# A change to a kernel

A Trainium2 kernel in raw Bass. Each change is traced through the code before it is run; then its result is given, and at the end why.

## The inputs

The reference program's inputs, by name, type and shape:

~~~text
x: float32 [16, 100, 512]
ctx_2048: float32 [16, 361, 512]
mask_BxS2_bk0: bool [16, 361]
g_xattn: float32 [1]
g_ffn: float32 [1]
L0_xattn_norm_w: float32 [512]
L0_xattn_wq: float32 [512, 512]
L0_xattn_wk: float32 [512, 512]
L0_xattn_wv: float32 [512, 512]
L0_xattn_wo: float32 [512, 512]
L0_xattn_wg: float32 [512, 512]
L0_ffn_gate_up_packed: int32 [2816, 64]
L0_ffn_gate_up_scales: float16 [4, 2816]
L0_ffn_down_packed: int32 [512, 176]
L0_ffn_down_scales: float16 [11, 512]
~~~

## The kernel

This version passes the check below. Parts that the changes do not touch are left out, as marked.

~~~python
from contextlib import ExitStack
import numpy as np
import concourse.bass as bass
from concourse import mybir
F32, F32R, BF16, F16 = mybir.dt.float32, mybir.dt.float32r, mybir.dt.bfloat16, mybir.dt.float16
I32, I16, U8 = mybir.dt.int32, mybir.dt.int16, mybir.dt.uint8
ALU = mybir.AluOpType
ACT = mybir.ActivationFunctionType
AXIS_X = mybir.AxisListType.X
B, L, D = 16, 100, 512
M = 361
HEADS, HD = 16, 32
KT = D // 128
NB = 4
# ... lines 15 to 17 left out
HPG = HEADS // HG
TAIL = 96
# ... lines 20 to 24 left out
VW = HD + 2
HALF = D // 2
# ... lines 27 to 30 left out
TG = 320
# ... lines 32 to 40 left out
UP_PIECES, DOWN_PIECES = KINDS.count("u") * (GROUPS - 1), KINDS.count("d") * (GROUPS - 1)
LEFT = [sum(1 if k == "u" else 2 for k in KINDS[:q]) for q in range(len(KINDS) + 1)]
LN_EPS, RMS_EPS = 1e-5, 1e-6
def build(nc, x, ctx_tail, ctx_full, mask, mask_tail, g_xattn, g_ffn, norm_w, wq, wk, wv, wo, wg,
          packed, gu_scales, dn_scales, identity, shifts, x1_dram, gu_dram, dn_dram, out):
    es = ExitStack()
    with es:
        def sem(name):
            return es.enter_context(nc.semaphore(name))
# ... lines 50 to 55 left out
        normw = sb(es, "normw", [128, KT], F32)
# ... lines 57 to 67 left out
        W, raw = {}, {}
        def weight(name):
            hi = sb(phase_a, f"{name}_hi", [128, KT, D], F32R)
            with ExitStack() as arrival:
                raw[name] = sb(arrival, f"{name}_raw", [128, KT, D], F32)
            W[name] = [hi, sb(phase_a, f"{name}_lo", [128, KT, D], F32R)]
# ... lines 74 to 79 stand in the diff
        scale_a = sb(phase_a, "scale_a", [128, 2 * D], F16)
        left = [sb(phase_a, f"left{s}", [128, 2 * D], F32R) for s in range(2)]
        weight("wq")
        weight("wk")
        ctxT = [sb(phase_a, f"ctxT_{half}", [128, KT, KC], F32R) for half in ("hi", "lo")]
        weight("wg")
# ... lines 86 to 99 left out
        weight("wo")
        xa = sb(phase_a, "xa", [L, 2, D], F32)
# ... lines 102 to 104 left out
        gate = [sb(phase_a, f"gate{b}", [L, D], F32) for b in range(NB)]
# ... lines 106 to 110 left out
        def down_tiles(tiles):
            for c in tiles:
                wdn[c] = [sb(phase_b, f"wdn{c}_{half}", [128, D], F32R) for half in ("hi", "lo")]
# ... lines 114 to 119 left out
        mn = [sb(phase_b, f"mn{m}", [128, D], F32) for m in range(3)]
        xb = sb(phase_b, "xb", [128, 3, D], F32)
        xr = [sb(phase_b, "xr0", [128, D], F32)]
# ... lines 123 to 125 left out
        yo = [sb(phase_b, "yo0", [128, D], F32)]
# ... lines 127 to 133 left out
        xr.append(sb(phase_b, "xr1", [128, D], F32))
# ... lines 135 to 144 left out
        yo.append(sb(phase_b, "yo1", [128, D], F32))
# ... lines 146 to 148 left out
        FLAGS = bank[7]
        s_ident = sem("identity_loaded")
        s_shift, s_scales = sem("shifts_loaded"), sem("gate_up_scales_loaded")
        s_mask = sem("mask_loaded")
        s_normw = sem("norm_w_loaded")
        s_gates = sem("gate_scalars_loaded")
        s_w = {name: sem(f"{name}_loaded") for name in ("wq", "wk", "wv", "wg", "wo")}
        s_x = [sem(f"x_loaded{b}") for b in range(NB)]
        s_x1st = [sem(f"x1_stored{b}") for b in range(NB)]
        s_ctx, s_mraw = sem("ctx_loaded"), sem("tail_mask_loaded")
        s_whole = {name: sem(f"{name}_hi_done") for name in s_w}
        s_split = {name: sem(f"{name}_split") for name in s_w}
        s_setup = sem("dve_setup")
        s_tanh = sem("gates_tanh")
# ... lines 163 to 202 left out
        HI, LO = 0, 1
# ... lines 204 to 226 left out
        def ring(first, count):
            return slice(first % RING, first % RING + count)
# ... lines 229 to 239 left out
        PASSES = ((HI, HI), (HI, LO), (LO, HI))
# ... lines 241 to 247 left out
        def product_lo_last(out_ap, lhs, rhs, tiles, wait_hi, wait_lo):
            wait_hi()
            for t in range(tiles):
                for p, a in enumerate((HI, LO)):
                    nc.tensor.matmul(out_ap, lhs(a, t), rhs(HI, t), start=t == 0 and p == 0, stop=False)
            last = None
            for t in range(tiles):
                wait_lo(t)
                last = nc.tensor.matmul(out_ap, lhs(HI, t), rhs(LO, t), start=False, stop=t == tiles - 1)
            return last
        HEAD = ["X0", "X1", "X2", "X3", "Q0", "K0"]
        BESIDE = {0: ["Q1", "B0"], 1: ["K1", "T3", "B1"], 2: ["O0"], 3: ["O1", "B2"], 4: ["Q2", "O2"], 5: ["O3", "K2", "T0"],
                  6: ["G0"], 7: ["Q3", "G1"], 8: ["K3", "X0"], 9: ["T1", "G2", "X1"], 10: ["G3", "X2"], 11: ["X3", "K0"],
                  12: ["Q0"], 13: ["T2", "A0"], 14: ["A1"], 15: ["A2"]}
        LOOP_FROM, AHEAD, SCORES_AT = 6, 2, 2
# ... lines 263 to 269 left out
        SPLIT_JOBS = [n for n in CYCLE if n[0] in "XQKABT"]
# ... lines 271 to 278 left out
        SPLIT_OF_LAST = sum(n[0] == "T" for n in OF_LAST)
        def order(c):
            return {0: FIRST_CYCLE, GROUPS: LAST_CYCLE}.get(c, CYCLE) if isinstance(c, int) else CYCLE
        BANK_OF = dict(G0=0, Q3=2, G1=1, K3=0, X0=3, T1=2, G2=1, X1=0, G3=1, X2=0, X3=2, K0=1, Q0=0, T2=2, A0=1, A1=0, A2=2,
# ... lines 283 to 286 left out
        def users(c):
            if not isinstance(c, int) or 0 < c < GROUPS:
# ... lines 289 to 292 left out
        def bank_of(c, name):
            return ({0: BANK_OF_FIRST, GROUPS - 1: BANK_OF_THIRD, GROUPS: BANK_OF_LAST}.get(c, BANK_OF) if isinstance(c, int) else BANK_OF)[name]
        def job_bank(c, name):
            return bank[bank_of(c, name)]
        def split_count(c, name):
            if isinstance(c, int) and c in (0, GROUPS):
                before = len(SPLIT_JOBS) * c - SPLIT_OF_LAST if c else 0
                return before + [n for n in order(c) if n in SPLIT_JOBS].index(name) + 1
# ... lines 301 to 303 left out
        def exists(c, name):
            return not isinstance(c, int) or (1 <= c if name in OF_LAST else 0 <= c < GROUPS)
        def before_in_bank(c, name, number):
            while True:
# ... lines 308 to 312 left out
                if isinstance(c, int) and c < 0:
# ... lines 314 to 317 left out
        def step_ahead(g, i):
            g, i = (g, i + AHEAD) if i + AHEAD < STEPS else (g + 1, i + AHEAD - STEPS)
            return [(g, i)] if not isinstance(g, int) or g < GROUPS else []
        def scores_at(g, i):
# ... lines 322 to 324 left out
            return [(g, hg)] if not isinstance(g, int) or g < GROUPS else []
        def last_step(g, i):
            return (g, i - 1) if i else (g - 1, STEPS - 1)
        def value_cols(name, vh, rows, blk):
            c, half = int(name[1]), "AB".index(name[0])
            cols = slice(HPG * 2 * VW * half, HPG * 2 * VW * (half + 1))
            return vb[vh][rows, c, blk, cols].rearrange("p (h w) -> p h w", w=VW)[:, :, 0:HD]
# ... lines 332 to 334 left out
        FULL_JOBS = [f"V{c}" for c in range(CHUNKS)] + ["X"] + [f"{k}{hg}" for hg in range(HG) for k in "KQT"]
# ... lines 336 to 340 left out
        def _(sp):
# ... lines 342 to 345 left out
                sp.dma_start(xn[:, b, :], x[b]).then_inc(s_x[b], 16)
            sp.dma_start(ident[:, :], identity).then_inc(s_ident, 16)
            sp.dma_start(normw[:, :], norm_w).then_inc(s_normw, 16)
            def load_weight(name, w):
# ... lines 350 to 360 stand in the diff
            sp.dma_start(scale16[:, :], gu_scales).then_inc(s_scales, 16)
            def load_residual(g, b):
                sp.dma_start(xa[:, b % 2, :], x[bass.ds(NB * g + b, 1)].rearrange("o t d -> (o t) d")).then_inc(s_xa[b % 2], 16)
            def load_tokens(g, b):
                sp.wait_ge(s_pj, split_count(g, f"X{b}"))
# ... lines 366 to 383 left out
            def load_piece(g, q):
                sp.dma_start(words[q % 2][:, :], packed[bass.ds(len(KINDS) * g + q, 1), :, :].broadcast_to([4, 32, D]))\
                  .then_inc(s_words[q % 2], 16)
            def load_scales(g, d):
                sp.dma_start(scale[:, :], dn_scales[bass.ds(KINDS.count("d") * g + d, 1), :].broadcast_to([128, 2 * D]))\
                  .then_inc(s_dscale, 16)
            def keep(g, q, r):
                sp.wait_ge(s_left, LEFT[-1] * g + LEFT[q] + r + 1)
                if KINDS[q] == "u":
                    to = gu_dram[bass.ds(KINDS.count("u") * g + KINDS[:q].count("u"), 1), :, :]
                else:
                    to = dn_dram[bass.ds(2 * (KINDS.count("d") * g + KINDS[:q].count("d")) + r, 1), :, :]
                s = (LEFT[q] + r) % 2
                sp.dma_start(to.rearrange("o p c -> (o p) c"), left[s][:, :].bitcast(F32)).then_inc(s_kept[s], 16)
            def behind_decoding(g, q, stage, last):
# ... lines 399 to 403 left out
                if stage == 4 and not (last and "d" not in KINDS[q + 1:]):
                    load_scales(g, KINDS[:q].count("d") + 1)
# ... lines 406 to 412 left out
            def load_down(tiles):
                for c in tiles:
                    for half in range(2):
                        sp.dma_start(wdn[c][half][:, :].bitcast(F32), dn_dram[2 * (c // 2) + half, :, D * (c % 2):D * (c % 2) + D])\
# ... lines 417 to 436 left out
            def cycle(g, last=False):
                for i in range(LOOP_FROM, LOOP_FROM + STEPS):
# ... lines 439 to 442 left out
                    for name in BESIDE[i]:
                        if name[0] == "X" and not last:
# ... lines 445 to 535 left out
        def _(pool):
            nc.gpsimd.memset(halfpow[:, :], -0.5).then_inc(s_pconst, 1)
            nc.gpsimd.memset(ones[:, :], 1.0).then_inc(s_pconst, 1)
            def mask_bias(g):
                wait_apart(pool, s_mraw, 16 * (g + 1))
                if not isinstance(g, int) or g:
                    wait_apart(pool, s_sc, STEPS * g)
                nc.gpsimd.tensor_scalar(mb[:, :], mraw[:, :], 1.0, MASKED, ALU.subtract, ALU.mult).then_inc(s_mb, 1)
            def ctx_lo(g, k):
                pool.wait_ge(s_ctxhi, KT * g + k + 1)
                nc.gpsimd.tensor_tensor(ctxT[LO][:, k, :], ctx_raw[:, k, :], ctxT[HI][:, k, :].bitcast(F32),
                                        ALU.subtract).then_inc(s_ctxlo, 1)
# ... lines 548 to 561 left out
            def weight_lo(name, k):
                pool.wait_ge(s_whole[name], k + 1)
                nc.gpsimd.tensor_tensor(W[name][LO][:, k, :], raw[name][:, k, :], W[name][HI][:, k, :].bitcast(F32), ALU.subtract)\
                  .then_inc(s_split[name], 1)
            nc.gpsimd.memset(vb[HI][:, :, :, :].bitcast(F32), 0.0).then_inc(s_vones, 1)
            nc.gpsimd.memset(vb[LO][:, :, :, :].bitcast(F32), 0.0).then_inc(s_vones, 1)
# ... lines 568 to 570 left out
            for n, (c, first, count, blk) in enumerate((c, *seg) for c in range(CHUNKS) for seg in SEGMENTS[c]):
                wait_apart(pool, s_vones, n + 2)
                nc.gpsimd.memset(vb[HI][first:first + count, c, blk, :].rearrange("p (h w) -> p h w", w=VW)[:, :, HD:HD + 1].bitcast(F32),
                                 1.0).then_inc(s_vones, 1)
            wait_apart(pool, s_vones, VALUES_SET)
            for k in range(KT):
                ctx_lo(0, k)
            mask_bias(0)
# ... lines 579 to 584 stand in the diff
                nc.gpsimd.tensor_tensor(rstd[:, 0:3], var[:, 0:3], halfpow[:, 0:3], ALU.pow).then_inc(s_bpow, 1)
            def hidden_lo(j, t):
                n = FT * j + t
                pool.wait_ge(s_hhi, n + 1)
                cols = ring(TG * j, TG)
                nc.gpsimd.tensor_tensor(hT[t][LO][:, cols], hidden[n % 2][:, :], hT[t][HI][:, cols].bitcast(F32), ALU.subtract)\
# ... lines 591 to 651 left out
        def _(act):
            def weight_hi(name, k):
                if k == 0:
                    act.wait_ge(s_w[name], 16)
                src = raw[name][:, k, :]
                if name in ("wq", "wg"):
                    nc.scalar.activation(W[name][HI][:, k, :], src, ACT.Copy, scale=normw[:, k:k + 1]).then_inc(s_whole[name], 1)
                else:
                    nc.scalar.activation(W[name][HI][:, k, :], src, ACT.Copy).then_inc(s_whole[name], 1)
            def ctx_hi(g, k):
                if k == 0:
                    act.wait_ge(s_ctx, 16 * (g + 1))
                    if not isinstance(g, int) or g:
                        act.wait_ge(s_pj, split_count(g - 1, "K3"))
                nc.scalar.activation(ctxT[HI][:, k, :], ctx_raw[:, k, :], ACT.Copy).then_inc(s_ctxhi, 1)
            def job_hi(c, name):
                n = int(name[1])
                src = job_bank(c, name)
                if name[0] == "G":
                    act.wait_ge(s_g, NB * owner(c, name) + n + 1)
                    if not isinstance(owner(c, name), int) or owner(c, name):
                        act.wait_ge(s_x1st[n], 16 * owner(c, name) + 16)
                    nc.scalar.activation(gate[n][:, :], src[0:L, :], ACT.Tanh, scale=0.5).then_inc(s_gate, 1)
                    return
                act.wait_ge(s_pj, split_count(c, name))
                if name[0] in "AB":
                    for first, count, blk in SEGMENTS[n]:
                        rows = slice(first, first + count)
                        last = nc.scalar.activation(value_cols(name, HI, rows, blk),
                                                    src[rows, 0:HALF].rearrange("p (h d) -> p h d", d=HD), ACT.Copy)
                elif name[0] == "X":
                    last = nc.scalar.activation(xT[HI][:, :, L * n:L * n + L],
                                                src[:, 0:KT * L].rearrange("p (k t) -> p k t", k=KT), ACT.Copy)
                elif name[0] == "Q":
                    last = nc.scalar.activation(qT[HI][:, :], src[:, 0:GT], ACT.Copy, scale=HD ** -0.5)
                elif name[0] == "K":
                    last = nc.scalar.activation(kT[HI][:, :], src[:, 0:KC], ACT.Copy)
                else:
                    last = nc.scalar.activation(oT[HI][:, n, :], src[:, 0:GT], ACT.Copy)
                last.then_inc(s_pjhi, 1)
            def exp_step(g, i):
                n = STEPS * g + i
                act.wait_ge(s_max, n + 1)
                if not isinstance(n, int) or n >= 2:
                    act.wait_ge(s_pt, n - 1)
                for b in range(NB):
                    cols = slice(TAIL * b, TAIL * b + TAIL)
                    last = nc.scalar.activation(probs[i % 2][:, cols], SC[i % HPG][0:L, cols], ACT.Exp, bias=nmax[:, i % 4, b:b + 1])
                last.then_inc(s_exp, 1)
            def probsT_hi(g, i):
                n = STEPS * g + i
                act.wait_ge(s_pt, n + 1)
                if not isinstance(n, int) or n >= 2:
                    act.wait_ge(s_pv, n - 1)
                nc.scalar.activation(pT[i % 2][HI][:, :, :].rearrange("k c t -> k (c t)"), PT[:, 0:CHUNKS * L],
                                     ACT.Copy).then_inc(s_pthi, 1)
            def step(g, i, last=False):
# ... lines 709 to 711 left out
                for job in beside(g, i):
                    if job[1][0] != "O":
                        job_hi(*job)
# ... lines 715 to 726 left out
            act.wait_ge(s_gates, 32)
            nc.scalar.activation(tanhs[:, :], gates[:, :], ACT.Tanh).then_inc(s_tanh, 1)
            act.wait_ge(s_setup, 3)
            act.wait_ge(s_ident, 16)
# ... lines 731 to 750 stand in the diff
                nc.scalar.activation(mT[j % 2][HI][:, :, 128 * m:128 * m + rows],
                                     turned(j, m)[:, 0:KT * rows].rearrange("p (k t) -> p k t", k=KT), ACT.Copy).then_inc(s_mthi, 1)
            def full_hi(b, name):
                act.wait_ge(f_pj, full_count(b, name))
                n = int(name[1:] or 0)
                if name[0] == "V":
                    last = nc.scalar.activation(vb[HI][:, n, 0, :].rearrange("p (h w) -> p h w", w=VW)[:, :, 0:HD],
                                                FJ[:, :].rearrange("p (h d) -> p h d", d=HD), ACT.Copy)
                elif name[0] == "X":
                    last = nc.scalar.activation(xT[HI][:, :, 0:L], FJ[:, 0:KT * L].rearrange("p (k t) -> p k t", k=KT), ACT.Copy)
                elif name[0] == "Q":
                    last = nc.scalar.activation(qT[HI][:, 0:L], FJ[:, 0:L], ACT.Copy, scale=HD ** -0.5)
                elif name[0] == "K":
                    last = nc.scalar.activation(kT[HI][:, :], FJ[:, 0:KC], ACT.Copy)
                else:
                    last = nc.scalar.activation(oT[HI][:, n, 0:L], FJ[:, 0:L], ACT.Copy)
                last.then_inc(f_pjhi, 1)
            def scale_product(j, t, i, k):
# ... lines 769 to 772 left out
                nc.scalar.activation(part[n % 2][i][k][:, :], product_bank(j, t, i, k)[:, 0:TG], ACT.Copy,
                                     scale=scale32[:, t, i, k:k + 1]).then_inc(s_ea, 1)
            def tanh_gate(j, t):
                n = FT * j + t
                act.wait_ge(s_gate_sum, n + 1)
                nc.scalar.activation(tgate[n % 2][:, :], part[n % 2][0][0][:, :], ACT.Tanh, scale=0.5).then_inc(s_tg, 1)
            def hidden_hi(j, t):
# ... lines 780 to 783 left out
                nc.scalar.activation(hT[t][HI][:, ring(TG * j, TG)], hidden[n % 2][:, :], ACT.Copy).then_inc(s_hhi, 1)
# ... lines 785 to 815 left out
            with act.If(tails_do(act)):
                exp_step(0, 0)
                act.wait_ge(s_vones, 2)
                job_hi(0, "A0")
                exp_step(0, 1)
                job_hi(0, "A1")
                job_hi(0, "A2")
                for i in range(LOOP_FROM):
                    step(0, i)
                    for name in ("wg", "wo") if i < KT else ():
                        weight_hi(name, i)
# ... lines 827 to 833 left out
                for part_of in AT_LAST:
                    if part_of == "T3":
                        job_hi(GROUPS, "T3")
                    elif isinstance(part_of, int):
                        ffn_tile(0, part_of)
                rest()
            with act.Else():
                for name in ("wg", "wo"):
                    for k in range(KT):
                        weight_hi(name, k)
                act.wait_ge(s_vones, 2)
                act.wait_ge(s_pjlo, len(HEAD))
                with act.Fori(0, B) as b:
# ... lines 847 to 864 left out
                    nc.scalar.activation(gate[0][:, :], FJ[0:L, :], ACT.Tanh, scale=0.5).then_inc(f_gate, 1)
# ... lines 866 to 874 left out
        def _(dve):
            dve.sem_inc(s_gated, NB)
            nc.vector.memset(mv[:, :, :], 0.0).then_inc(s_setup, 1)
            def weight_lo(name, k):
                dve.wait_ge(s_whole[name], k + 1)
                lo, hi = W[name][LO][:, k, :], W[name][HI][:, k, :].bitcast(F32)
                if name in ("wq", "wg"):
                    last = nc.vector.scalar_tensor_tensor(lo, raw[name][:, k, :], normw[:, k:k + 1], hi, ALU.mult, ALU.subtract)
                else:
                    last = nc.vector.tensor_tensor(lo, raw[name][:, k, :], hi, ALU.subtract)
                last.then_inc(s_split[name], 1)
            def job_lo(c, name):
                n = int(name[1])
                dve.wait_ge(s_pjhi, split_count(c, name))
                src = job_bank(c, name)
                if name[0] in "AB":
                    for first, count, blk in SEGMENTS[n]:
                        rows = slice(first, first + count)
                        last = nc.vector.tensor_tensor(value_cols(name, LO, rows, blk), src[rows, 0:HALF].rearrange("p (h d) -> p h d", d=HD),
                                                       value_cols(name, HI, rows, blk).bitcast(F32), ALU.subtract)
                elif name[0] == "X":
                    last = nc.vector.tensor_tensor(xT[LO][:, :, L * n:L * n + L], src[:, 0:KT * L].rearrange("p (k t) -> p k t", k=KT),
                                                   xT[HI][:, :, L * n:L * n + L].bitcast(F32), ALU.subtract)
                elif name[0] == "Q":
                    last = nc.vector.scalar_tensor_tensor(qT[LO][:, :], src[:, 0:GT], HD ** -0.5, qT[HI][:, :].bitcast(F32),
                                                          ALU.mult, ALU.subtract)
                elif name[0] == "K":
                    last = nc.vector.tensor_tensor(kT[LO][:, :], src[:, 0:KC], kT[HI][:, :].bitcast(F32), ALU.subtract)
                else:
                    last = nc.vector.tensor_tensor(oT[LO][:, n, :], src[:, 0:GT], oT[HI][:, n, :].bitcast(F32), ALU.subtract)
                last.then_inc(s_pjlo, 1)
            def layer_stats(g, b):
# ... lines 907 to 912 left out
                nc.vector.tensor_scalar(var[0:L, b:b + 1], mv[0:L, b, 1:2], 1.0 + RMS_EPS, LN_EPS * RMS_EPS, ALU.mult, ALU.add)\
                  .then_inc(s_ln, 1)
            def normalise(g, b):
                dve.wait_ge(s_pow, NB * g + b + 1)
                nc.vector.tensor_scalar(xn[:, b, :], xn[:, b, :], mv[0:L, b, 0:1], rstd[0:L, b:b + 1], ALU.subtract, ALU.mult)\
                  .then_inc(s_xn, 1)
            def row_max(g, i):
                dve.wait_ge(s_sc, STEPS * g + i + 1)
                nc.vector.tensor_reduce(nmax[:, i % 4, :], SC[i % HPG][0:L, 0:KC].rearrange("t (b k) -> t b k", b=NB),
                                        AXIS_X, ALU.max, negate=True).then_inc(s_max, 1)
            def probsT_lo(g, i):
                dve.wait_ge(s_pthi, STEPS * g + i + 1)
                nc.vector.tensor_tensor(pT[i % 2][LO][:, :, :].rearrange("k c t -> k (c t)"), PT[:, 0:CHUNKS * L],
                                        pT[i % 2][HI][:, :, :].rearrange("k c t -> k (c t)").bitcast(F32), ALU.subtract)\
                  .then_inc(s_ptlo, 1)
            def attn_norm(g, i):
# ... lines 929 to 933 left out
                nc.vector.tensor_tensor(o[hg % 2][:, :, HD * h:HD * h + HD], pv[:, :, 0:HD],
                                        rinv[:, i % 4, :].unsqueeze(2).broadcast_to([L, NB, HD]), ALU.mult).then_inc(s_on, 1)
            def output(g, b):
# ... lines 937 to 939 left out
                nc.vector.scalar_tensor_tensor(gate[b][:, :], gate[b][:, :], 1.0, job_bank(g + 1, f"O{b}")[0:L, :],
                                               ALU.add, ALU.mult).then_inc(s_gated, 1)
                dve.wait_ge(s_gated, NB + n + 1)
                dve.wait_ge(s_xa[b % 2], 32 * g + 16 * (b // 2 + 1))
                nc.vector.scalar_tensor_tensor(gate[b][:, :], gate[b][:, :], coef_a[0:L, bass.ds(n, 1)], xa[:, b % 2, :],
                                               ALU.mult, ALU.add).then_inc(s_x1, 1)
            def step(g, i, last=False, cycle=None):
# ... lines 947 to 952 left out
                if not isinstance(g, int) or g or i:
                    attn_norm(*last_step(g, i))
                for ahead in step_ahead(g, i):
                    row_max(*ahead)
# ... lines 957 to 963 left out
                for c, name in beside(g, i):
                    if name[0] == "O":
                        output(c - 1, int(name[1]))
                    elif name[0] != "G":
                        job_lo(c, name)
# ... lines 969 to 986 left out
                normalise(0, b)
            dve.wait_ge(s_flags, 1)
            nc.vector.tensor_reduce(headmax[:, :], FLAGS[0:1, B:2 * B], AXIS_X, ALU.max).then_inc(s_setup, 1)
            dve.wait_ge(s_setup, 6)
# ... lines 991 to 1004 stand in the diff
            job_lo(0, "K0")
            SIGN, MAGNITUDE = 0x80008000 - (1 << 32), 0x0E000E00
            def decode(g, q, stage):
                n, d = len(KINDS) * g + q, KINDS.count("d") * g + KINDS[:q].count("d")
                word, code = words[q % 2], fp4[:, :]
                down = KINDS[q] == "d"
                if stage == 0:
                    dve.wait_ge(s_words[q % 2], 16 * (len(KINDS) // 2 * g + q // 2 + 1))
                    nc.vector.tensor_scalar(word[:, :], word[:, :], shift[:, 0:1], None, ALU.logical_shift_left).then_inc(s_shifted, 1)
                    if down:
                        dve.wait_ge(s_dscale, 16 * (d + 1))
                        nc.vector.tensor_scalar(scale_a[:, :].bitcast(I16), scale[:, :].bitcast(I16), -2, None,
                                                ALU.bitwise_and).then_inc(s_scale, 1)
                elif stage == 1:
# ... lines 1019 to 1021 left out
                    if down:
                        dve.wait_ge(s_scale, d + 1)
                        nc.vector.tensor_tensor(scale[:, :], scale[:, :], scale_a[:, :], ALU.subtract).then_inc(s_scaleb, 1)
# ... lines 1025 to 1027 left out
                elif stage == 3:
# ... lines 1029 to 1031 left out
                    if down:
                        nc.vector.tensor_tensor(left[m % 2][:, :], code.bitcast(F16), scale_a[:, :], ALU.mult).then_inc(s_left, 1)
                    else:
                        nc.vector.tensor_copy(left[m % 2][:, :], code.bitcast(F16)).then_inc(s_left, 1)
                elif down:
# ... lines 1037 to 1039 left out
                    nc.vector.tensor_tensor(left[m % 2][:, :], code.bitcast(F16), scale[:, :], ALU.mult).then_inc(s_left, 1)
            def scales_cast():
                dve.wait_ge(s_shift, 16)
                dve.wait_ge(s_scales, 16)
                nc.vector.tensor_scalar(scale32[:, :, :, :].rearrange("p t i k -> p (t i k)"), scale16[:, :], FP4_UNIT, None,
                                        ALU.mult).then_inc(s_unit, 1)
# ... lines 1046 to 1059 left out
            def ffn_normalise(j, m):
# ... lines 1061 to 1063 left out
                for g in range(KT):
                    cols = slice(128 * g, 128 * g + 128)
                    last = nc.vector.tensor_scalar(mn[m][0:rows, cols].rearrange("t (e p) -> t p e", e=4),
                                                   xb[0:rows, m, cols].rearrange("t (p e) -> t p e", e=4), mv[0:rows, m, 0:1],
                                                   rstd[0:rows, m:m + 1], ALU.subtract, ALU.mult)
                last.then_inc(s_mn, 1)
            def mT_lo(j, m):
                rows = ROWS[m]
                dve.wait_ge(s_mthi, 3 * j + m + 1)
                nc.vector.tensor_tensor(mT[j % 2][LO][:, :, 128 * m:128 * m + rows],
                                        turned(j, m)[:, 0:KT * rows].rearrange("p (k t) -> p k t", k=KT),
                                        mT[j % 2][HI][:, :, 128 * m:128 * m + rows].bitcast(F32), ALU.subtract).then_inc(s_mtlo, 1)
            def full_lo(b, name):
                dve.wait_ge(f_pjhi, full_count(b, name))
                n = int(name[1:] or 0)
                if name[0] == "V":
                    cols = [vb[half][:, n, 0, :].rearrange("p (h w) -> p h w", w=VW)[:, :, 0:HD] for half in (HI, LO)]
                    last = nc.vector.tensor_tensor(cols[LO], FJ[:, :].rearrange("p (h d) -> p h d", d=HD), cols[HI].bitcast(F32), ALU.subtract)
                elif name[0] == "X":
                    last = nc.vector.tensor_tensor(xT[LO][:, :, 0:L], FJ[:, 0:KT * L].rearrange("p (k t) -> p k t", k=KT),
                                                   xT[HI][:, :, 0:L].bitcast(F32), ALU.subtract)
                elif name[0] == "Q":
                    last = nc.vector.scalar_tensor_tensor(qT[LO][:, 0:L], FJ[:, 0:L], HD ** -0.5, qT[HI][:, 0:L].bitcast(F32),
                                                          ALU.mult, ALU.subtract)
                elif name[0] == "K":
                    last = nc.vector.tensor_tensor(kT[LO][:, :], FJ[:, 0:KC], kT[HI][:, :].bitcast(F32), ALU.subtract)
                else:
                    last = nc.vector.tensor_tensor(oT[LO][:, n, 0:L], FJ[:, 0:L], oT[HI][:, n, 0:L].bitcast(F32), ALU.subtract)
                last.then_inc(f_pjlo, 1)
            def scale_add(j, t, i, k):
# ... lines 1094 to 1097 left out
                nc.vector.scalar_tensor_tensor(onto, product_bank(j, t, i, k)[:, 0:TG], scale32[:, t, i, k:k + 1], onto,
                                               ALU.mult, ALU.add).then_inc(s_ed, 1)
            def gated(j, t):
# ... lines 1101 to 1104 left out
                nc.vector.scalar_tensor_tensor(hidden[n % 2][:, :], tgate[n % 2][:, :], 1.0, part[n % 2][0][0][:, :], ALU.add, ALU.mult)\
                  .then_inc(s_sg, 1)
            def times_up(j, t):
# ... lines 1108 to 1110 left out
                nc.vector.tensor_tensor(hidden[n % 2][:, :], hidden[n % 2][:, :], part[n % 2][1][0][:, :], ALU.mult).then_inc(s_h, 1)
            def mean_square(n):
                slot, rows = n % 2, OTILES[n]
                dve.wait_ge(s_sq, n + 1)
                nc.vector.tensor_scalar(ms[0:rows, slot:slot + 1], ssq[0:rows, slot:slot + 1], 1.0 / D, RMS_EPS * (2 / FP4_UNIT) ** 2,
                                        ALU.mult, ALU.add).then_inc(s_ms, 1)
            def output_tile(n):
                slot, rows = n % 2, OTILES[n]
                dve.wait_ge(s_rr, n + 1)
                nc.vector.tensor_scalar(coef_y[0:rows, slot:slot + 1], rrms[0:rows, slot:slot + 1], tanhs[0:rows, 1:2], None,
                                        ALU.mult).then_inc(s_cy, 1)
                dve.wait_ge(s_cy, n + 1)
                dve.wait_ge(s_xr[slot], 16 * (n // 2 + 1))
                nc.vector.scalar_tensor_tensor(yo[slot][0:rows, :], bank[6 + slot][0:rows, :], coef_y[0:rows, slot:slot + 1],
                                               xr[slot][0:rows, :], ALU.mult, ALU.add).then_inc(s_yo, 1)
# ... lines 1126 to 1145 left out
            def rest():
# ... lines 1147 to 1151 left out
                times_up(FGROUPS - 1, FT - 1)
                for n in tiles_done(FGROUPS, 0):
                    output_tile(n)
                for n in TILES_BESIDE[FGROUPS]:
# ... lines 1156 to 1163 stand in the diff
                    step(0, i)
                    if i < KT:
                        weight_lo("wg", i)
                scales_cast()
# ... lines 1168 to 1174 left out
                for part_of in AT_LAST:
                    if part_of == "H":
                        attn_norm(GROUPS - 1, STEPS - 1)
                    elif part_of == "T3":
                        job_lo(GROUPS, "T3")
                    elif isinstance(part_of, int):
                        ffn_tile(0, part_of)
                    else:
# ... lines 1183 to 1188 stand in the diff
                dve.wait_ge(s_vones, VALUES_SET)
                dve.wait_ge(s_mb, 1)
                for half in range(2):
                    nc.vector.memset(ctxT[half][:, :, M:KC].bitcast(F32), 0.0).then_inc(f_ctx, 1)
# ... lines 1193 to 1196 left out
                with dve.Fori(0, B) as b:
                    dve.wait_ge(f_load, 48 * b + 48)
                    nc.vector.tensor_scalar(mb[:, 0:M], mraw[:, 0:M], 1.0, MASKED, ALU.subtract, ALU.mult).then_inc(f_bias, 1)
# ... lines 1200 to 1203 left out
                    nc.vector.tensor_scalar(var[0:L, 0:1], mv[0:L, 0, 1:2], 1.0 + RMS_EPS, LN_EPS * RMS_EPS, ALU.mult, ALU.add)\
                      .then_inc(f_ln, 1)
                    dve.wait_ge(f_pow, b + 1)
                    nc.vector.tensor_scalar(xn[:, 0, :], xa[:, 0, :], mv[0:L, 0, 0:1], rstd[0:L, 0:1], ALU.subtract, ALU.mult)\
                      .then_inc(f_xn, 1)
                    dve.wait_ge(f_ctxhi, b + 1)
                    for k in range(KT):
                        last = nc.vector.tensor_tensor(ctxT[LO][:, k, 0:M], ctx_raw[:, k, 0:M], ctxT[HI][:, k, 0:M].bitcast(F32),
                                                       ALU.subtract)
# ... lines 1213 to 1215 left out
                    for hg in range(HG):
                        full_lo(b, f"K{hg}")
                        full_lo(b, f"Q{hg}")
                        for h in range(HPG):
# ... lines 1220 to 1223 left out
                            nc.vector.tensor_tensor(pT[0][LO][:, :, :].rearrange("k c t -> k (c t)"), PT[:, 0:CHUNKS * L],
                                                    pT[0][HI][:, :, :].rearrange("k c t -> k (c t)").bitcast(F32), ALU.subtract)\
# ... lines 1226 to 1229 left out
                            nc.vector.tensor_scalar(o[0][:, 0, HD * h:HD * h + HD], PV[0:L, 0:HD], rinv[:, h, 0:1], None, ALU.mult)\
# ... lines 1231 to 1234 left out
                    nc.vector.scalar_tensor_tensor(gate[1][:, :], gate[0][:, :], 1.0, FO[0:L, :], ALU.add, ALU.mult)\
                      .then_inc(f_gated, 1)
                    dve.wait_ge(f_gated, b + 1)
                    nc.vector.scalar_tensor_tensor(xa[:, 0, :], gate[1][:, :], coef_a[0:L, bass.ds(b, 1)], xa[:, 0, :],
                                                   ALU.mult, ALU.add).then_inc(f_x1, 1)
# ... lines 1240 to 1256 left out
        def _(pe):
            def open_bank(c, name, number):
                before = before_in_bank(c, name, number)
                if before is None:
                    return
                c, other = before
# ... lines 1263 to 1271 left out
            def job(c, name):
# ... lines 1273 to 1275 left out
                if name[0] in "AB":
                    cols = slice(HALF * "AB".index(name[0]), HALF * "AB".index(name[0]) + HALF)
                    last = product(dst[:, 0:HALF], lambda a, k: ctxT[a][:, k, CHUNK * n:CHUNK * n + CHUNK],
                                   lambda a, k: W["wv"][a][:, k, cols], KT)
                elif name[0] == "K":
                    weights, context = (lambda a, k: W["wk"][a][:, k, 128 * n:128 * n + 128]), (lambda a, k: ctxT[a][:, k, :])
# ... lines 1282 to 1286 left out
                elif name[0] == "X":
# ... lines 1288 to 1290 left out
                elif name[0] == "Q":
                    weights, tokens = (lambda a, k: W["wq"][a][:, k, 128 * n:128 * n + 128]), (lambda a, k: xT[a][:, k, :])
# ... lines 1293 to 1301 left out
                elif name[0] == "G":
                    last = product(dst[0:L, :], lambda a, k: xT[a][:, k, L * n:L * n + L], lambda a, k: W["wg"][a][:, k, :], KT)
                    last.then_inc(s_g, 1)
                    return
                else:
                    pe.wait_ge(s_pjhi, split_count(c, "T3"))
                    for k in range(KT):
                        for half in (HI, LO):
                            nc.tensor.matmul(dst[0:L, :], oT[HI][:, k, L * n:L * n + L], W["wo"][half][:, k, :],
                                             start=k == 0 and half == HI, stop=False)
                    pe.wait_ge(s_pjlo, split_count(c, "T3"))
                    for k in range(KT):
                        last = nc.tensor.matmul(dst[0:L, :], oT[LO][:, k, L * n:L * n + L], W["wo"][HI][:, k, :],
# ... lines 1315 to 1318 left out
            def scores(g, hg):
# ... lines 1320 to 1327 left out
                for p, (qh, kh) in enumerate(PASSES):
                    if p == 1:
                        pe.wait_ge(s_pjlo, split_count(g, behind))
                    for b in range(NB):
                        keys = slice(TAIL * b, TAIL * b + TAIL)
                        for h in range(HPG):
                            rows = slice(HD * h, HD * h + HD)
# ... lines 1335 to 1339 left out
            def transpose_probs(g, i):
                n = STEPS * g + i
                pe.wait_ge(s_exp, n + 1)
                if not isinstance(n, int) or n:
# ... lines 1344 to 1347 left out
            def attend(g, i):
# ... lines 1349 to 1352 left out
                if not isinstance(n, int) or n:
# ... lines 1354 to 1359 left out
            def step(g, i, last=False):
                transpose_probs(g, i)
                if not isinstance(g, int) or g or i:
                    attend(*last_step(g, i))
                for ahead in scores_at(g, i):
                    scores(*ahead)
                if isinstance(g, int) and (g, i) == (0, 5):
# ... lines 1367 to 1372 stand in the diff
                    transpose_tile(0, TURNED_AT[i])
                if last and i in FIRST_AT:
                    ffn_tile(0, FIRST_AT[i], True)
            pe.wait_ge(s_pconst, 2)
            pe.wait_ge(s_setup, 5)
            nc.tensor.matmul(FLAGS[0:L, 0:2 * B], ones[0:B, :], flagdiag[:, :, :].rearrange("p f b -> p (f b)"), start=True, stop=True)\
              .then_inc(s_flags, 1)
            pe.wait_ge(s_ident, 16)
            for b in range(NB):
# ... lines 1382 to 1388 stand in the diff
                wait_apart(pe, s_mn, 3 * j + m + 1)
                if j == 2 and m == 0:
                    pe.wait_ge(s_mtlo, 6)
                elif j != 1 and (j or m):
# ... lines 1393 to 1410 left out
            def full_job(b, name):
# ... lines 1412 to 1416 left out
                if name[0] == "V":
                    last = product(FJ[:, :], lambda a, k: ctxT[a][:, k, CHUNK * n:CHUNK * n + CHUNK],
                                   lambda a, k: W["wv"][a][:, k, :], KT)
                elif name[0] == "X":
# ... lines 1421 to 1423 left out
                elif name[0] == "Q":
                    last = product(FJ[:, 0:L], lambda a, k: W["wq"][a][:, k, 128 * n:128 * n + 128],
                                   lambda a, k: xT[a][:, k, 0:L], KT)
                elif name[0] == "K":
                    last = product(FJ[:, 0:KC], lambda a, k: W["wk"][a][:, k, 128 * n:128 * n + 128],
# ... lines 1429 to 1433 left out
            def products(j, t, i, beside_attention):
# ... lines 1435 to 1438 left out
                for k in range(KT):
                    open_bank_of(FT * j + t, KT * i + k, beside_attention)
                    for half in (HI, LO):
                        last = nc.tensor.matmul(product_bank(j, t, i, k)[:, 0:TG], wgu[t][:, k, 128 * i:128 * i + 128], mT[j % 2][half][:, k, :],
                                                start=half == HI, stop=half == LO)
                    last.then_inc(s_gu, 1)
            def down(n, c):
                rows, slot = OTILES[n], n % 2
                cols = ring(128 * n, rows)
# ... lines 1448 to 1452 left out
                for p, (a, b) in enumerate(PASSES):
                    last = nc.tensor.matmul(bank[6 + slot][0:rows, :], hT[c][a][:, cols], wdn[c][b][:, :],
# ... lines 1455 to 1475 left out
            with pe.If(tails_do(pe)):
                scores(0, 0)
                pe.wait_ge(s_split["wv"], KT)
                job(0, "A0")
# ... lines 1480 to 1485 stand in the diff
                with pe.Fori(0, GROUPS - 1) as g:
                    for i in range(LOOP_FROM, STEPS):
                        step(g, i)
                    for i in range(LOOP_FROM):
# ... lines 1490 to 1492 left out
                for part_of in AT_LAST:
                    if part_of == "H":
                        attend(GROUPS - 1, STEPS - 1)
                    elif isinstance(part_of, int):
                        ffn_tile(0, part_of, True)
                    else:
# ... lines 1499 to 1506 stand in the diff
                        full_job(b, name)
                    pe.wait_ge(f_bias, b + 2)
                    for hg in range(HG):
                        full_job(b, f"K{hg}")
                        full_job(b, f"Q{hg}")
                        pe.wait_ge(f_pjlo, full_count(b, f"Q{hg}"))
                        for h in range(HPG):
                            rows = slice(HD * h, HD * h + HD)
# ... lines 1515 to 1534 left out
                    product(FJ[0:L, :], lambda a, k: xT[a][:, k, 0:L], lambda a, k: W["wg"][a][:, k, :], KT).then_inc(f_g, 1)
                    product(FO[0:L, :], lambda a, k: oT[a][:, k, 0:L], lambda a, k: W["wo"][a][:, k, :], KT).then_inc(f_o, 1)
# ... lines 1537 to 1542 left out
INPUTS = ("x", "ctx_tail", "ctx_full", "mask", "mask_tail", "g_xattn", "g_ffn", "norm_w", "wq", "wk", "wv", "wo", "wg",
# ... lines 1544 to 1549 left out
def lay_out(inputs):
# ... lines 1551 to 1562 left out
    down = np.ascontiguousarray(a["L0_ffn_down_packed"].T).view(np.int16).reshape(FF // 8, D, 2).transpose(0, 2, 1).reshape(FT, 32, D)
    down = np.pad(down, ((0, 2 * DOWN_PIECES - FT), (0, 0), (0, 0))).reshape(DOWN_PIECES, 2, 32, D).transpose(0, 2, 1, 3).reshape(DOWN_PIECES, 32, 1024)
# ... lines 1565 to 1567 left out
    dn_scales = np.pad(a["L0_ffn_down_scales"], ((0, 2 * DOWN_PIECES - FT), (0, 0))).reshape(DOWN_PIECES, 2 * D)
    shifts = 12 - 4 * (np.arange(128).reshape(128, 1) // 32)
    return {
        "x": a["x"], "ctx_tail": tail, "ctx_full": ctx_t, "mask": keep, "mask_tail": keep[:, M - TAIL:].reshape(GROUPS, KC),
        "g_xattn": a["g_xattn"], "g_ffn": a["g_ffn"], "norm_w": a["L0_xattn_norm_w"].reshape(KT, 128).T,
        **{n: a[f"L0_xattn_{n}"].T for n in ("wq", "wk", "wv", "wo", "wg")},
# ... lines 1574 to 1577 left out
def kernel(**inputs):
# ... lines 1579 to 1587 left out
    args.append(nc.dram_tensor("x1_scratch", (B, L, D), F32, kind="Internal").ap())
    args.append(nc.dram_tensor("gate_up_scratch", (UP_PIECES, 128, 2 * D), F32, kind="Internal").ap())
    args.append(nc.dram_tensor("down_scratch", (2 * DOWN_PIECES, 128, 2 * D), F32, kind="Internal").ap())
    args.append(nc.dram_tensor("out_x", (B, L, D), F32, kind="ExternalOutput").ap())
# ... lines 1592 to 1594 left out
~~~

## The check

Each version is built for the chip and then run in the instruction-level simulator with its race detector on. The run must end, and the outputs must be finite and agree with the reference within bounds. A version can fail by a data race, a semaphore race, a deadlock, NaN or inf, wrong values, a read of memory that it has not written, or a refusal by the build. The simulator fills memory that was never written with NaN and refuses most reads of bytes that still belong to an earlier tile.

## Change 1, to the kernel above

~~~diff
--- before.py
+++ after.py
@@ -74,6 +74,7 @@
         weight("wv")
         ctx_raw = sb(phase_a, "ctx_raw", [128, KT, KC], F32)
         xn = sb(phase_a, "xn", [L, NB, D], F32)
+        FIRST, OTHERS = slice(0, 128), slice(128, D)
         words = [sb(phase_a, f"words{s}", [128, D], I32) for s in range(2)]
         fp4 = sb(phase_a, "fp4", [128, D], I32)
         scale = sb(phase_a, "scale", [128, 2 * D], F16)
@@ -350,11 +351,15 @@
                 sp.dma_start(raw[name][:, :, :], w.rearrange("(k p) n -> p k n", p=128)).then_inc(s_w[name], 16)
             def load_tail_mask(g):
                 sp.dma_start(mraw[:, :], mask_tail[bass.ds(g, 1), :].broadcast_to([128, KC])).then_inc(s_mraw, 16)
-            load_weight("wq", wq)
+            def load_columns(name, w, cols):
+                sp.dma_start(raw[name][:, :, cols], w.rearrange("(k p) n -> p k n", p=128)[:, :, cols]).then_inc(s_w[name], 16)
+            load_columns("wq", wq, FIRST)
             sp.dma_start(ctx_raw[:, :, :], ctx_tail[0]).then_inc(s_ctx, 16)
+            load_columns("wk", wk, FIRST)
             sp.dma_start(mraw[:, :], mask_tail[0:1, :].broadcast_to([128, KC])).then_inc(s_mraw, 16)
-            load_weight("wk", wk)
             load_weight("wv", wv)
+            load_columns("wq", wq, OTHERS)
+            load_columns("wk", wk, OTHERS)
             load_weight("wg", wg)
             load_weight("wo", wo)
             sp.dma_start(shift[:, :], shifts).then_inc(s_shift, 16)
@@ -579,6 +584,10 @@
             for k in (0, 1):
                 weight_lo("wv", k)
             for k in range(KT):
+                pool.wait_ge(s_whole["wk"], k + 2)
+                nc.gpsimd.tensor_tensor(W["wk"][LO][:, k, OTHERS], raw["wk"][:, k, OTHERS], W["wk"][HI][:, k, OTHERS].bitcast(F32), ALU.subtract)\
+                  .then_inc(s_split["wk"], 1)
+            for k in range(KT):
                 weight_lo("wo", k)
             def ffn_rstd(j):
                 pool.wait_ge(s_bln, 3 * j + 3)
@@ -731,20 +740,26 @@
             for f in range(2):
                 nc.scalar.activation(flagdiag[:, f, :], ident[0:B, 0:B], ACT.Copy, scale=flags[:, f:f + 1]).then_inc(s_setup, 1)
             act.wait_ge(s_normw, 16)
+            def queries_hi(cols, count):
+                act.wait_ge(s_w["wq"], count)
+                for k in range(KT):
+                    nc.scalar.activation(W["wq"][HI][:, k, cols], raw["wq"][:, k, cols], ACT.Copy, scale=normw[:, k:k + 1])\
+                      .then_inc(s_whole["wq"], 1)
+            queries_hi(FIRST, 16)
+            for b in range(NB):
+                job_hi(0, f"X{b}")
+            act.wait_ge(s_w["wk"], 16)
+            nc.scalar.activation(W["wk"][HI][:, :, FIRST], raw["wk"][:, :, FIRST], ACT.Copy).then_inc(s_whole["wk"], 1)
             for k in range(KT):
-                weight_hi("wq", k)
-                if k >= 2:
-                    job_hi(0, f"X{k - 2}")
-            for k in range(KT):
-                if k < 2:
-                    job_hi(0, f"X{k + 2}")
                 ctx_hi(0, k)
-            for k in range(KT):
-                weight_hi("wk", k)
+            job_hi(0, "Q0")
             for k in range(KT):
                 weight_hi("wv", k)
-            job_hi(0, "Q0")
             job_hi(0, "K0")
+            queries_hi(OTHERS, 32)
+            act.wait_ge(s_w["wk"], 32)
+            for k in range(KT):
+                nc.scalar.activation(W["wk"][HI][:, k, OTHERS], raw["wk"][:, k, OTHERS], ACT.Copy).then_inc(s_whole["wk"], 1)
             def mT_hi(j, m):
                 act.wait_ge(s_mt, 3 * j + m + 1)
                 rows = ROWS[m]
@@ -991,14 +1006,17 @@
             nc.vector.tensor_scalar(tailsdo[:, :], headmax[:, :], -1.0, 1.0, ALU.mult, ALU.add).then_inc(s_setup, 1)
             dve.wait_ge(s_tanh, 1)
             nc.vector.tensor_scalar(coef_a[0:L, :], FLAGS[0:L, 0:B], tanhs[0:L, 0:1], 0.5, ALU.mult, ALU.mult).then_inc(s_setup, 1)
-            for k in range(KT):
-                weight_lo("wq", k)
-                if k >= 2:
-                    job_lo(0, f"X{k - 2}")
-            for b in (2, 3):
+            def queries_lo(cols, before):
+                for k in range(KT):
+                    dve.wait_ge(s_whole["wq"], before + k + 1)
+                    nc.vector.scalar_tensor_tensor(W["wq"][LO][:, k, cols], raw["wq"][:, k, cols], normw[:, k:k + 1],
+                                                   W["wq"][HI][:, k, cols].bitcast(F32), ALU.mult, ALU.subtract).then_inc(s_split["wq"], 1)
+            queries_lo(FIRST, 0)
+            for b in range(NB):
                 job_lo(0, f"X{b}")
-            for k in range(KT):
-                weight_lo("wk", k)
+            dve.wait_ge(s_whole["wk"], 1)
+            nc.vector.tensor_tensor(W["wk"][LO][:, :, FIRST], raw["wk"][:, :, FIRST], W["wk"][HI][:, :, FIRST].bitcast(F32), ALU.subtract)\
+              .then_inc(s_split["wk"], 1)
             job_lo(0, "Q0")
             for k in (2, 3):
                 weight_lo("wv", k)
@@ -1156,8 +1174,9 @@
                     mean_square(n)
                     output_tile(n)
             with dve.If(tails_do(dve)):
-                for i in range(AHEAD):
-                    row_max(0, i)
+                row_max(0, 0)
+                queries_lo(OTHERS, KT)
+                row_max(0, 1)
                 for c in range(CHUNKS):
                     job_lo(0, f"A{c}")
                 for i in range(LOOP_FROM):
@@ -1183,6 +1202,7 @@
                         output(GROUPS - 1, int(part_of[1]))
                 rest()
             with dve.Else():
+                queries_lo(OTHERS, KT)
                 for k in range(KT):
                     weight_lo("wg", k)
                 dve.wait_ge(s_pjlo, len(HEAD))
@@ -1367,6 +1387,8 @@
                     pe.wait_ge(s_split["wg"], KT)
                 for c, name in beside(g, i):
                     job(c, name)
+                if isinstance(g, int) and (g, i) == (0, 0):
+                    pe.wait_ge(s_split["wk"], 1 + KT)
                 if last and i in TURNED_AT:
                     if i == min(TURNED_AT):
                         pe.wait_ge(s_gate, NB * (GROUPS - 1) + 2)
@@ -1382,7 +1404,7 @@
                 job(0, f"X{b}")
             pe.wait_ge(s_split["wq"], KT)
             job(0, "Q0")
-            pe.wait_ge(s_split["wk"], KT)
+            pe.wait_ge(s_split["wk"], 1)
             job(0, "K0")
             def transpose_tile(j, m):
                 rows = ROWS[m]
@@ -1480,6 +1502,7 @@
                 job(0, "A1")
                 pe.wait_ge(s_vones, VALUES_SET)
                 job(0, "A2")
+                pe.wait_ge(s_split["wq"], 2 * KT)
                 for i in range(LOOP_FROM):
                     step(0, i)
                 pe.wait_ge(s_split["wo"], KT)
@@ -1499,8 +1522,8 @@
                         job(GROUPS, part_of)
                 rest()
             with pe.Else():
-                for name in ("wv", "wg", "wo"):
-                    pe.wait_ge(s_split[name], KT)
+                for name, parts in (("wq", 2 * KT), ("wk", 1 + KT), ("wv", KT), ("wg", KT), ("wo", KT)):
+                    pe.wait_ge(s_split[name], parts)
                 pe.wait_ge(s_pjlo, len(HEAD))
                 with pe.Fori(0, B) as b:
                     for name in FULL_JOBS[0:CHUNKS + 1]:
~~~

### Trace

**1. Hunks, in order.**
- Host: slices `FIRST` = 0:128 and `OTHERS` = 128:512.
- SP: the whole loads of `wq` and `wk` become two column loads each, and all increments go to `s_w["wq"]` and `s_w["wk"]`.
- Pool: four subtractions on `wk` `OTHERS`, waiting `s_whole["wk"]` 2..5 and incrementing `s_split["wk"]`.
- ACT: `queries_hi(FIRST, 16)`, X0..X3, one `wk` FIRST copy, ctx, Q0, wv, K0, then `queries_hi(OTHERS, 32)` and four `wk` OTHERS copies.
- DVE: `queries_lo(FIRST, 0)`, X0..X3, one `wk` FIRST subtraction. In both branches it later runs `queries_lo(OTHERS, KT)`.
- PE: K0 waits `s_split["wk"]` 1. In the tail branch `s_split["wq"]` 8 comes before step 0 and `s_split["wk"]` 5 at the end of step (0,0). The Else branch waits full counts.

**2. Columns and KT.** D is 512, so KT = 4. FIRST is 128 wide and OTHERS 384. Job Q0 reads `128 * n:128 * n + 128` with n = 0, columns 0..127, and K0 the same. Both use only FIRST columns. Q1 and K1 read 128..255, which are OTHERS.

**3. Bytes under `raw` and `lo`.** In `weight`, `raw[name]` belongs to `arrival`, which closes before `lo` is allocated with the same shape, so `lo` probably lies over `raw`. Could the second load overwrite a finished `lo`? The first `lo` writes touch columns 0..127 and the OTHERS load writes 128..511, so the columns are disjoint. Each subtraction writes the same elements of `raw` that it reads, as the whole-row form did. Pool writes `wk` `lo` OTHERS for chunk k only after ACT has made its `hi` (`s_whole["wk"]` at k + 2). ACT increments once for FIRST and four times for OTHERS, so chunk 0 is the 2nd and chunk 3 the 5th.

**4. `s_split["wk"]`, two incrementing engines.** DVE adds 1 for FIRST and Pool adds 4. Can PE's `pe.wait_ge(s_split["wk"], 1)` be met by Pool? Pool's first increment needs `s_whole["wk"]` at 2, and that comes from ACT after `job_hi(0, "K0")`. That job waits `s_pj` from PE's K0, which itself follows the wait for 1. Pool's increment therefore depends on that wait having passed, leaving only DVE's increment to meet it. The later wait for 5 takes the sum of all increments, so their order is immaterial.

**5. `s_split["wq"]` and `s_whole["wq"]`.** DVE alone increments the former: 1..4 for FIRST, 5..8 for OTHERS. PE waits 4 before Q0 and 8 before step 0, where Q1 is first read. `queries_lo(OTHERS, KT)` waits `s_whole["wq"]` at 5..8, exactly ACT's second four. The last trip, k = 3, waits 8.

**6. Deadlock through the new order.** PE: X0..X3, Q0 after split 4, K0 after `wk` split 1. ACT supplies `wq` FIRST, X0..X3, `wk` FIRST, then ctx `hi`, with nothing in front that needs K0. Its Q0 copy needs PE's Q0, which needs DVE's X `lo` and `wq` `lo`, all earlier on DVE. DVE's Q0 follows `wk` FIRST, which ACT issues before Q0. ACT's wv precedes its K0, and DVE takes wv chunks 2 and 3 before K0; Pool takes 0 and 1.
In the branch, DVE runs `row_max(0, 0)`, then the OTHERS queries, whose ACT writes lie before ACT's branch. PE's `scores(0, 0)` needs Q0 and K0, and none of the OTHERS columns. PE's wait for `wq` 8 comes after A0..A2 on PE, and DVE reaches its last OTHERS subtraction without needing A. No cycle appears in the printed lines. The lines inside `scores` and `open_bank` are left out.

**7. K1 and the `wk` wait.** BESIDE puts K1 in step 1, and the new wait for 5 stands at the end of step (0,0), after Q1 and B0. Step 1 is issued after it. The Else branch waits `("wq", 8)`, `("wk", 5)` and the rest before its loop, while DVE performs `queries_lo(OTHERS, KT)` there too. Pool's four subtractions stand before the branch code shown.

**8. Operand legality.** The ACT copy over `[:, :, FIRST]` is a three-dimensional SBUF pattern with partitions in dim 0. The Pool subtraction uses SBUF operands only. DVE's inputs are SBUF at one start partition. None of these meets a stated limit.

**9. `s_w["wq"]`, two DMAs.** SP issues, without a wait between them:
`load_columns("wq", wq, FIRST)`, ctx, `load_columns("wk", wk, FIRST)`, mraw, wv, `load_columns("wq", wq, OTHERS)`, `load_columns("wk", wk, OTHERS)`.
Each `load_columns` ends in `.then_inc(s_w[name], 16)`. ACT's first wait is `act.wait_ge(s_w["wq"], count)` with count 16. What keeps the OTHERS load from contributing to that 16? It would need SP to wait for the FIRST load before issuing OTHERS, and the diff shows no such wait in the run of load lines.

Can FIFO on SP close it? No. The Trainium skill's DMA page says that completion is not FIFO per issuing engine: a DMA is spread over up to 16 engines, each posting its own +1. It warns that with two DMAs in flight on one semaphore, a wait for the first 16 can pass before the first has fully landed.

By hand: the row dim is 128 partitions, so k = 16 for each load. Suppose 15 engines have posted for FIRST and one engine has already run on to its OTHERS share: 15 + 1 = 16 and the wait passes. ACT then reads `raw["wq"][:, 0, 0:128]` on partitions whose engine has not delivered.

**10. `s_w["wk"]`.** `act.wait_ge(s_w["wk"], 16)` guards the FIRST copy, and both `wk` loads are on SP's queue before any wait on either. This is the same fault. The waits for 32 are sound, since both loads must be complete.

**11. Contrast within the kernel.** `s_gates` is waited at 32, its printed wait asking for more than one load's 16. `s_x` has one semaphore per batch of a group. The old `s_w` carried one load each, so 16 was its full count. The change alone makes 16 a partial count.

**12. Weighing.** The jobs, the columns and the split counts hold. What remains is a wait for 16 that increments of two unordered DMAs can meet, on `s_w["wq"]` first and then `s_w["wk"]`. A stale read of `raw` would follow from that same wait, so the semaphore race ranks first. It does not depend on timing for a detector that examines which increments can satisfy a wait. The forecast is a semaphore race at ACT's first wait on `s_w["wq"]`. The doubt is whether the detector treats loads of one queue as ordered.

Verdict before the run: it fails with a semaphore race (chance of passing: 13 in 100).

### Result

The version failed with a semaphore race.

~~~text
SemaphoreRace: Activation (I-1768) waits for semaphore $106 wq_loaded >= 16, which can be met by SP (I-61) (incremented it to 16) and also by SP (I-66) (incremented it to 32): on hardware the wait may pass after either.
~~~

## Trying a fix

Steps 9 and 10 found this fault. In the message, I-61 is the `FIRST` load of `wq`, I-66 its `OTHERS` load, and I-1768 the wait for 16 in `queries_hi`. `wk` has the same slip. Each `OTHERS` load needs its own semaphore, which keeps all loads in flight.

~~~diff
--- before.py
+++ after.py
@@ -155,4 +155,5 @@
         s_gates = sem("gate_scalars_loaded")
         s_w = {name: sem(f"{name}_loaded") for name in ("wq", "wk", "wv", "wg", "wo")}
+        s_others = {name: sem(f"{name}_others_loaded") for name in ("wq", "wk")}
         s_x = [sem(f"x_loaded{b}") for b in range(NB)]
         s_x1st = [sem(f"x1_stored{b}") for b in range(NB)]
@@ -352,13 +353,13 @@
             def load_tail_mask(g):
                 sp.dma_start(mraw[:, :], mask_tail[bass.ds(g, 1), :].broadcast_to([128, KC])).then_inc(s_mraw, 16)
-            def load_columns(name, w, cols):
-                sp.dma_start(raw[name][:, :, cols], w.rearrange("(k p) n -> p k n", p=128)[:, :, cols]).then_inc(s_w[name], 16)
-            load_columns("wq", wq, FIRST)
+            def load_columns(name, w, cols, loaded):
+                sp.dma_start(raw[name][:, :, cols], w.rearrange("(k p) n -> p k n", p=128)[:, :, cols]).then_inc(loaded[name], 16)
+            load_columns("wq", wq, FIRST, s_w)
             sp.dma_start(ctx_raw[:, :, :], ctx_tail[0]).then_inc(s_ctx, 16)
-            load_columns("wk", wk, FIRST)
+            load_columns("wk", wk, FIRST, s_w)
             sp.dma_start(mraw[:, :], mask_tail[0:1, :].broadcast_to([128, KC])).then_inc(s_mraw, 16)
             load_weight("wv", wv)
-            load_columns("wq", wq, OTHERS)
-            load_columns("wk", wk, OTHERS)
+            load_columns("wq", wq, OTHERS, s_others)
+            load_columns("wk", wk, OTHERS, s_others)
             load_weight("wg", wg)
             load_weight("wo", wo)
@@ -741,10 +742,10 @@
                 nc.scalar.activation(flagdiag[:, f, :], ident[0:B, 0:B], ACT.Copy, scale=flags[:, f:f + 1]).then_inc(s_setup, 1)
             act.wait_ge(s_normw, 16)
-            def queries_hi(cols, count):
-                act.wait_ge(s_w["wq"], count)
+            def queries_hi(cols, loaded):
+                act.wait_ge(loaded["wq"], 16)
                 for k in range(KT):
                     nc.scalar.activation(W["wq"][HI][:, k, cols], raw["wq"][:, k, cols], ACT.Copy, scale=normw[:, k:k + 1])\
                       .then_inc(s_whole["wq"], 1)
-            queries_hi(FIRST, 16)
+            queries_hi(FIRST, s_w)
             for b in range(NB):
                 job_hi(0, f"X{b}")
@@ -757,6 +758,6 @@
                 weight_hi("wv", k)
             job_hi(0, "K0")
-            queries_hi(OTHERS, 32)
-            act.wait_ge(s_w["wk"], 32)
+            queries_hi(OTHERS, s_others)
+            act.wait_ge(s_others["wk"], 16)
             for k in range(KT):
                 nc.scalar.activation(W["wk"][HI][:, k, OTHERS], raw["wk"][:, k, OTHERS], ACT.Copy).then_inc(s_whole["wk"], 1)
~~~

Each of the four column loads now raises a semaphore that no other load raises, so every wait for 16 counts one whole load. Two semaphores are added; the total is not printed. The remaining risk is a fault the first one hid, in the shared `s_split["wk"]` or in `lo` lying over `raw`. Ordered increments and disjoint columns speak against both, so a pass is likely. Chance of passing: 84 in 100.

The patched version passed the check.

The run confirms that the patched version passes the same check; it was not run on a chip. The patch cures the fault, and both column splits and the order of SP's loads stay, at the price of two semaphores. "Each `OTHERS` load needs its own semaphore" is too strong: a wait on SP before each second load would also close the race, but would hold SP's queue. The `wk` hunk was not tested alone.

## Why change 1 failed

The rule is in the Trainium skill's DMA page: completion is not FIFO per issuing engine, and an intermediate semaphore value does not tell which bytes have landed. A chip could be harmed too, since the message says that on hardware the wait may pass after either increment (not run). Before the change `s_w` carried one whole load per weight, so 16 was that load's full count.

The trace in hindsight. The forecast was right. Step 9 decided it, with the uncontrolled second load and the 15 + 1 = 16 count. The recount agrees: `s_split["wq"]` reaches 8, `s_split["wk"]` 5, and `s_whole["wk"]` 5. The doubt in step 12, whether loads of one queue count as ordered, is settled: the detector does not treat them so here. Step 10's second fault, on `s_w["wk"]`, was not reported, and its lines are mended in the patched version. Step 3 guessed at the overlay of `lo` on `raw` ("probably"), and step 6 left the inside of `scores` and `open_bank` open. The patched version keeps both arrangements, and its run ended without a fault there.

To carry over. When one DMA is split into two that raise the same semaphore, check each wait for the first part's count: unless the second is issued only after that count was waited for, its engines can fill it, even from the same queue.
